# A change to a kernel

A Trainium2 kernel in Tile. Each change is traced through the code before it is run; then its result is given, and at the end why.

## The inputs

From the reference program:

~~~python
kernel_name = 'mk_adj_resnorm_d4_adj_128_351ec7'
~~~

The reference program's inputs, by name, type and shape:

~~~text
x: float32 [4096, 128]
adj: float32 [4096, 4096]
L0_gnn_W: float32 [128, 128]
L0_gnn_a: float32 [256, 1]
L1_gnn_W0: float32 [3, 128, 256]
L1_gnn_b0: float32 [256]
L1_gnn_W1: float32 [3, 256, 128]
L1_gnn_b1: float32 [128]
L2_gnn_weight: float32 [128, 128]
L2_gnn_att_src: float32 [1, 4, 32]
L2_gnn_att_dst: float32 [1, 4, 32]
L2_gnn_bias: float32 [128]
L3_gnn_W_self: float32 [128, 128]
L3_gnn_W_neigh: float32 [128, 128]
~~~

## The kernel

This version passes the check below. Parts that the changes do not touch are left out, as marked.

~~~python
from collections import deque
from contextlib import ExitStack
import numpy as np
import concourse.bass as bass
import concourse.tile as tile
from concourse import mybir
from concourse.masks import make_identity
from concourse._compat import with_exitstack
F32 = mybir.dt.float32
BF16 = mybir.dt.bfloat16
I32 = mybir.dt.int32
AF = mybir.ActivationFunctionType
ALU = mybir.AluOpType
AX = mybir.AxisListType
PSUM = bass.MemoryType.PSUM
P = 128
IB = 512
TB = IB // P
WB = 2 * IB
OWN = 704
# ... lines 21 to 25 left out
def adj_resnorm_d4(ctx: ExitStack, tc: tile.TileContext, x_in, xT_in, adj, adjT, w0g, w0gT, a0, w1a, b1a,
                   w1b, b1b, w2, w2T, att_src, att_dst, b2, w3s, w3n, out):
    nc = tc.nc
    N, F = x_in.shape
    NT = N // P
    NB = N // IB
    NW = N // WB
    HID = w1a.shape[2]
    HH = HID // P
    H = att_src.shape[1]
    FO = F // H
    const = ctx.enter_context(tc.tile_pool(name="const", bufs=1))
    state = ctx.enter_context(tc.tile_pool(name="state", bufs=1))
    small = ctx.enter_context(tc.tile_pool(name="small", bufs=3))
    def load_const(src, shape, name):
        t = const.tile(shape, F32, name=name)
        nc.scalar.dma_start(t, src)
        return t
    x = state.tile([P, NT, F], F32, name="x")
# ... lines 45 to 48 left out
    for g in range(NB):
        nc.scalar.dma_start(xT[:, g * IB:(g + 1) * IB], xT_in[:, g * IB:(g + 1) * IB])
    B1A = load_const(b1a, [P, HH], "B1A")
    B1B = load_const(b1b, [P, 1], "B1B")
    W2 = load_const(w2, [P, F], "W2")
    ATS = load_const(att_src.rearrange("o h f -> (h f) o"), [P, 1], "ATS")
    ATD = load_const(att_dst.rearrange("o h f -> (h f) o"), [P, 1], "ATD")
    B2R = load_const(b2.to_broadcast([P, F]), [P, F], "B2R")
    W2S = const.tile([P, F + H], F32, name="W2S")
    nc.scalar.dma_start(W2S[:, 0:F], w2T)
    W3 = const.tile([P, 2, F], F32, name="W3")
    nc.scalar.dma_start(W3[:, 0, :], w3n)
    nc.scalar.dma_start(W3[:, 1, :], w3s)
    ident = const.tile([P, P], F32, name="ident")
    make_identity(nc, ident)
    eps = const.tile([P, 1], F32, name="eps")
    nc.vector.memset(eps, LN_EPS)
    ones = const.tile([P, 1], F32, name="ones")
    nc.vector.memset(ones, 1.0)
    rdeg = const.tile([P, NT], F32, name="rdeg")
# ... lines 69 to 75 stand in the diff
    def later_constants(psum, name):
        with tc.tile_pool(name="setup", bufs=1) as pool:
            att = pool.tile([P, 2, H], F32, name="att")
            nc.vector.memset(att, 0.0)
            for h in range(H):
                hp = slice(h * FO, (h + 1) * FO)
                nc.vector.tensor_copy(att[hp, 0, h:h + 1], ATS[hp, :])
                nc.vector.tensor_copy(att[hp, 1, h:h + 1], ATD[hp, :])
            nc.vector.memset(WD, 0.0)
            pw = psum.tile([P, 2, H], F32, name=name)
            nc.tensor.matmul(pw, W2, att.rearrange("p s h -> p (s h)"), start=True, stop=True)
            nc.vector.tensor_copy(W2S[:, F:F + H], pw[:, 0, :])
            for part in range(3):
                nc.vector.tensor_copy(WD[:, 32 * part:32 * part + H], pw[:, 1, :])
            rows = pool.tile([96, H], F32, name="rows")
            nc.vector.tensor_reduce(rows, ident[0:96, :].rearrange("p (q c) -> p c q", q=4)[:, 0:H, 0:3], AX.X, ALU.add)
            nc.vector.tensor_copy(selD, rows[:, :, None].to_broadcast([96, H, P]))
            nc.vector.tensor_tensor(W3[:, 1, :], W3[:, 1, :], ident, ALU.add)
# ... lines 94 to 98 left out
    def chunk(pool, src, ib, c, name="chunk"):
        t = pool.tile([P, TB, IB], F32, name=name)
        nc.sync.dma_start(t, src[ib, c])
        return t
# ... lines 103 to 111 left out
    def normalize(r, g):
        tb = slice(g * TB, (g + 1) * TB)
        s = small.tile([P, TB], F32, name="rstd")
        nc.scalar.activation(s, mv[:, tb, 1], AF.Sqrt, bias=eps)
        nc.vector.reciprocal(s, s)
        for k in range(TB):
            nc.vector.tensor_scalar(r[:, k, :], r[:, k, :], mv[:, g * TB + k, 0:1], s[:, k:k + 1],
                                    op0=ALU.subtract, op1=ALU.mult)
    def normalize_x(g, pool, name):
        normalize(x[:, g * TB:(g + 1) * TB, :], g)
        p = transpose4(pool, name, lambda k: x[:, g * TB + k, :])
        nc.scalar.copy(xT[:, g * IB:(g + 1) * IB], p.rearrange("p k i -> p (k i)"))
    def layer0_general(ps_acc, ps_tr, ps_mm):
        nc.scalar.dma_start(xT, xT_in)
        nc.scalar.dma_start(x, x_in.rearrange("(t p) f -> p t f", p=P))
        with tc.tile_pool(name="g0", bufs=1) as l0:
            hw = state.tile([P, NT, F], F32, name="hw", tag="v")
            ep = l0.tile([P, N], F32, name="ep")
            em = l0.tile([P, N], F32, name="em")
            with tc.tile_pool(name="g0a", bufs=2) as l0a, tc.tile_pool(name="g0ld", bufs=4) as ld:
                u = l0a.tile([P, NT, 2], F32, name="u", bufs=1)
                for g in range(NB):
                    blk = slice(g * IB, (g + 1) * IB)
                    pT = ps_acc.tile([P, IB], F32, name="pacc")
                    nc.tensor.matmul(pT, W0, xT[:, blk], start=True, stop=True)
                    hwT = l0a.tile([P, IB], F32, name="hwT")
                    nc.scalar.copy(hwT, pT)
# ... lines 139 to 147 left out
                up = l0a.tile([P, NT, 2, 3], BF16, name="up", bufs=1)
                un = l0a.tile([P, NT, 2, 3], BF16, name="un", bufs=1)
# ... lines 150 to 155 left out
                sel = l0a.tile([6, 2, P], F32, name="sel", bufs=1)
                nc.vector.memset(sel, 0.0)
                nc.vector.memset(sel[0:3, 0, :], 1.0)
                nc.vector.tensor_scalar(sel[:, 1, :], sel[:, 0, :], -1.0, 1.0, op0=ALU.mult, op1=ALU.add)
                for ib in range(NB):
                    pe = ps_acc.tile([6, IB], F32, name="pacc")
                    for c in range(NB):
                        a = chunk(ld, adjT, ib, c)
# ... lines 164 to 167 left out
                        for k in range(TB):
# ... lines 169 to 171 left out
                            nc.tensor.matmul(pe, un[:, jt].rearrange("p s t -> p (s t)"), neg[:, k, :],
                                             start=False, stop=jt == NT - 1)
                    parts = l0a.tile([6, IB], F32, name="parts")
                    nc.scalar.copy(parts, pe)
                    for s, e in ((0, ep), (1, em)):
                        pb = ps_mm.tile([P, IB], F32, name="pmm")
                        nc.tensor.matmul(pb, sel[:, s, :], parts, start=True, stop=True)
                        blk = e[:, ib * IB:(ib + 1) * IB]
                        nc.scalar.copy(blk, pb)
                        nc.vector.scalar_tensor_tensor(blk, blk, ALPHA, blk, op0=ALU.mult, op1=ALU.max)
                lo = l0a.tile([P, 2], F32, name="lo", bufs=1)
# ... lines 183 to 185 left out
                for e in (ep, em):
                    nc.vector.tensor_scalar(e, e, lo[:, 0:1], GAP, op0=ALU.subtract, op1=ALU.add)
            with tc.tile_pool(name="g0r", bufs=2) as l0r:
                for t in range(NT):
                    a = l0r.tile([P, N], F32, name="arow")
                    nc.sync.dma_start(a.rearrange("p (w i) -> p w i", w=NW), adj[:, t // 2, :, t % 2, :].rearrange("w p i -> p w i"))
# ... lines 192 to 194 left out
                    nc.vector.scalar_tensor_tensor(s, a, 0.0, ep, op0=ALU.is_gt, op1=ALU.mult)
                    for h in range(4):
                        q = slice(h * N // 4, (h + 1) * N // 4)
                        sn = l0r.tile([P, N // 4], F32, name="sn")
                        nc.vector.scalar_tensor_tensor(sn, a[:, q], 0.0, em[:, q], op0=ALU.is_lt, op1=ALU.mult)
                        nc.vector.tensor_tensor_reduce(s[:, q], s[:, q], sn, 1.0, 0.0, ALU.add, ALU.max,
                                                       accum_out=mq[:, h:h + 1])
# ... lines 202 to 204 left out
                    nc.scalar.activation(s, s, AF.Exp, bias=m, accum_out=z)
                    nc.vector.reciprocal(z, z)
                    nc.vector.tensor_mul(s, s, a)
                    gT = l0r.tile([P, NT, P], F32, name="gT", bufs=1)
                    po = ps_acc.tile([P, F], F32, name="pacc")
                    for g in range(NB):
                        p = transpose4(ps_tr, "ptr", lambda k: s[:, (g * TB + k) * P:(g * TB + k + 1) * P])
                        nc.scalar.copy(gT[:, g * TB:(g + 1) * TB, :], p)
                    for jt in range(NT):
                        nc.tensor.matmul(po, gT[:, jt, :], hw[:, jt, :], start=jt == 0, stop=jt == NT - 1)
                    nc.vector.scalar_tensor_tensor(x[:, t, :], po, z, x[:, t, :], op0=ALU.mult, op1=ALU.add)
                    stats(x[:, t, :], t)
            for g in range(NB):
                normalize_x(g, ps_tr, "ptr")
    def layer0(ld, ps_acc, ps_tr, ps_mm):
        with tc.tile_pool(name="l0", bufs=1) as l0, tc.tile_pool(name="l0w", bufs=2) as l0w, \
                tc.tile_pool(name="l0k", bufs=3) as l0k, \
                tc.tile_pool(name="ps_den", bufs=2, space=PSUM) as ps_den:
            hw = state.tile([P, NT, F], F32, name="hw", tag="v")
            numT = state.tile([P, N], F32, name="numT", tag="yn")
            edges = xT
            u = l0.tile([P, NT, 2], F32, name="u")
            both = l0.tile([P, NT, 32], BF16, name="both")
            xp = l0.tile([P, NT, 32], BF16, name="xp")
# ... lines 229 to 274 left out
            def product(p, j, a, first, last):
                for k in range(TB):
                    nc.tensor.matmul(p, hw[:, j * TB + k, :], a[:, k, :], start=first and k == 0,
                                     stop=last and k == TB - 1)
# ... lines 279 to 283 left out
            def add(i, p, pe):
                for acc, part in ((numT, p), (edges, pe)):
                    blk = acc[:, i * IB:(i + 1) * IB]
# ... lines 287 to 296 left out
            for i in range(NB):
# ... lines 298 to 303 left out
                for n, j in enumerate(order):
# ... lines 305 to 309 left out
                    own = a
# ... lines 311 to 327 left out
                parts = l0w.tile([P, IB], F32, name="parts")
                nc.scalar.copy(parts, pe)
                sums = columns(parts)
                nc.vector.tensor_copy(e[:, tb], sums[:, :, 0])
                nc.vector.tensor_copy(den[:, tb], sums[:, :, 1])
                nc.vector.scalar_tensor_tensor(e[:, tb], e[:, tb], ALPHA, e[:, tb], op0=ALU.mult, op1=ALU.max)
                nc.vector.tensor_scalar(xe[:, tb], e[:, tb], -E_MAX, E_MAX, op0=ALU.max, op1=ALU.min)
                nc.scalar.activation(xe[:, tb], xe[:, tb], AF.Exp)
                nc.vector.tensor_mul(hw[:, tb, :], hw[:, tb, :], xe[:, tb][:, :, None].to_broadcast([P, TB, F]))
                split3(xp[:, tb, :], 3, xe[:, tb])
                nc.vector.tensor_copy(both[:, tb, 3:6], xp[:, tb, 3:6])
                rest = (i, p, pe, own, pos)
            last = NB * NB
            nc.vector.tensor_reduce(bad[:, last:last + 1], e, AX.X, ALU.max)
            nc.vector.tensor_scalar(bad[:, last:last + 1], bad[:, last:last + 1], E_MAX, None, op0=ALU.is_gt)
            nc.vector.tensor_reduce(bad[:, last + 1:last + 2], e, AX.X, ALU.min)
            nc.vector.tensor_scalar(bad[:, last + 1:last + 2], bad[:, last + 1:last + 2], -E_MAX, None, op0=ALU.is_lt)
            def finish(i):
                tb = slice(i * TB, (i + 1) * TB)
                nc.vector.tensor_add(den[:, tb], columns(edges[:, i * IB:(i + 1) * IB])[:, :, 1], den[:, tb])
                z = small.tile([P, TB], F32, name="z")
                nc.vector.tensor_scalar_max(z, den[:, tb], 1e-27)
                nc.vector.reciprocal(z, z)
                nc.vector.scalar_tensor_tensor(z, den[:, tb], 0.0, z, op0=ALU.is_gt, op1=ALU.mult)
                q = transpose4(ps_tr, "ptr", lambda k: numT[:, (i * TB + k) * P:(i * TB + k + 1) * P])
                for k in range(TB):
                    t = i * TB + k
                    nc.vector.scalar_tensor_tensor(x[:, t, :], q[:, k, :], z[:, k:k + 1], x[:, t, :],
                                                   op0=ALU.mult, op1=ALU.add)
                    stats(x[:, t, :], t)
                normalize_x(i, ps_tr, "ptr")
            finished = []
            todo = []
            late = [lambda: diagonal(*rest), lambda: above(NB - 3, kept[NB - 3]), lambda: above(NB - 2, kept[NB - 2])]
            late_done = [[NB - 1], [NB - 3], [NB - 2]]
            for i in range(NB - 3):
                p = None
                for j in range(i + 3, NB):
                    a = chunk(ld, adjT, i, j)
                    if p is None:
                        p = ps_acc.tile([P, IB], F32, name="pacc")
                        pe = ps_den.tile([P, IB], F32, name="pden")
                    edge_sums(pe, masks(a), j, xp, j == i + 3, j == NB - 1)
                    product(p, j, a, j == i + 3, j == NB - 1)
                    if i == 0 and j == i + 3:
                        late.pop(0)()
                        todo += late_done.pop(0)
                    elif todo:
                        finished.append(todo.pop(0))
                        finish(finished[-1])
                add(i, p, pe)
                todo.append(i)
                if late:
                    late.pop(0)()
                    todo += late_done.pop(0)
            for i in todo:
                finish(i)
                finished.append(i)
            total = small.tile([P, 2], F32, name="total")
            nc.vector.tensor_reduce(total[:, 0:1], bad, AX.X, ALU.add)
# ... lines 388 to 392 left out
    def network(usual):
        with ExitStack() as whole:
            enter = lambda **kw: whole.enter_context(tc.tile_pool(reuse_waits="tile", **kw))
            with ExitStack() as first, ExitStack() as l1h_pool:
                ps_acc, ps_tr, ps_mm = [first.enter_context(tc.tile_pool(name=n, bufs=2, space=PSUM, reuse_waits="tile"))
                                        for n in ("ps_acc", "ps_tr", "ps_mm")]
                if not usual:
                    layer0_general(ps_acc, ps_tr, ps_mm)
                    finished = list(range(NB))
                ld = enter(name="ld", bufs=5)
                if usual:
                    finished = layer0(ld, ps_acc, ps_tr, ps_mm)
                dv = state.tile([96, N], BF16, name="dv")
                l1w = enter(name="l1w", bufs=2)
                l1h = l1h_pool.enter_context(tc.tile_pool(name="l1h", bufs=1, reuse_waits="tile"))
# ... lines 408 to 411 left out
                def elu(dst, p, bias):
                    r = l1w.tile([P, IB], F32, name="elu_r")
                    n = l1w.tile([P, IB], F32, name="elu_n")
                    nc.scalar.activation(r, p, AF.Relu, bias=bias)
                    nc.vector.tensor_scalar(n, p, bias, 0.0, op0=ALU.add, op1=ALU.min)
                    nc.scalar.activation(n, n, AF.Exp)
                    nc.vector.scalar_tensor_tensor(dst, n, -1.0, r, op0=ALU.add, op1=ALU.add)
                def propagate(stationary, order=range(NB), beside=None):
                    for ib in range(NB):
                        p = ps_acc.tile([P, IB], F32, name="pacc")
                        for n, c in enumerate(order):
                            a = chunk(ld, adjT, ib, c)
                            for k in range(TB):
                                nc.tensor.matmul(p, stationary(c * TB + k), a[:, k, :], start=n == 0 and k == 0,
                                                 stop=n == NB - 1 and k == TB - 1)
                            if beside and n == 0:
                                beside(p, ib)
                        yield ib, slice(ib * IB, (ib + 1) * IB), p
                t1 = state.tile([P, NT, F], F32, name="t1", tag="yn")
# ... lines 431 to 436 left out
                for ib, blk, p in propagate(lambda jt: x[:, jt, :], finished):
                    nc.scalar.copy(t1T[:, blk], p)
                    q = transpose4(ps_tr, "ptr", lambda k: t1T[:, (ib * TB + k) * P:(ib * TB + k + 1) * P])
                    nc.vector.tensor_copy(t1[:, ib * TB:(ib + 1) * TB, :], q)
                v = state.tile([P, NT, F], F32, name="v")
                for ib, blk, p in propagate(lambda jt: t1[:, jt, :]):
                    t2T = l1w.tile([P, IB], F32, name="t2T")
                    nc.vector.scalar_tensor_tensor(t2T, p, 2.0, xT[:, blk], op0=ALU.mult, op1=ALU.subtract)
                    for hh in range(HH):
                        ph = ps_mm.tile([P, IB], F32, name="pmm")
                        for k, r in enumerate((xT[:, blk], t1T[:, blk], t2T)):
                            nc.tensor.matmul(ph, W1A[:, k, hh * P:(hh + 1) * P], r, start=k == 0, stop=k == 2)
                        elu(hT[:, hh, blk], ph, B1A[:, hh:hh + 1])
# ... lines 450 to 455 left out
                w = state.tile([P, NT, F], F32, name="w", tag="yn")
# ... lines 457 to 460 left out
                for ib, blk, p in propagate(lambda jt: v[:, jt, :], beside=times_w1):
                    lvT = l1w.tile([P, IB], F32, name="t2T")
                    nc.scalar.copy(lvT, p)
# ... lines 464 to 466 left out
                    for hh in range(HH):
                        nc.tensor.matmul(ph, wd[:, hh, :], hT[:, hh, blk], start=hh == 0, stop=hh == HH - 1)
                    nc.scalar.copy(h0T[:, blk], ph)
            ps_nd = enter(name="ps_nd", bufs=1, space=PSUM)
            ps_a = [enter(name="ps_a", bufs=1, space=PSUM)]
            ps_p = enter(name="ps_p", bufs=1, space=PSUM)
            ps_x = enter(name="ps_x", bufs=1, space=PSUM)
            hc = state.tile([P, NT, H, FO], F32, name="hc", tag="v")
            y = xT.rearrange("p (t f) -> p t f", f=F)
            first_sums = ExitStack()
            ps_first = first_sums.enter_context(tc.tile_pool(name="ps_first", bufs=1, space=PSUM, reuse_waits="tile"))
            l2w = enter(name="l2w", bufs=1)
            def block_end(ib, p):
# ... lines 480 to 487 stand in the diff
                for t in range(ib * TB, (ib + 1) * TB):
                    stats(x[:, t, :], t)
                s = small.tile([P, TB], F32, name="rstd")
                m = small.tile([P, TB], F32, name="mean")
                nc.scalar.activation(s, mv[:, tb, 1], AF.Sqrt, bias=eps)
                nc.vector.reciprocal(s, s)
                nc.vector.scalar_tensor_tensor(m, mv[:, tb, 0], -1.0, s, op0=ALU.mult, op1=ALU.mult)
                for k in range(TB):
                    r = x[:, ib * TB + k, :]
                    nc.scalar.activation(r, r, AF.Identity, bias=m[:, k:k + 1], scale=s[:, k:k + 1])
                yield
                yield
                q = transpose4(ps_x, "px", lambda k: x[:, ib * TB + k, :])
                nc.scalar.copy(xT[:, blk], q.rearrange("p k i -> p (k i)"))
                nc.gpsimd.tensor_tensor(x[:, tb, :], x[:, tb, :], B2R[:, None, :].to_broadcast([P, TB, F]), ALU.add)
                yield
                yield
                for half in range(2):
                    two = slice(ib * TB + 2 * half, ib * TB + 2 * half + 2)
                    pn = ps_x.tile([P, 2, F + H], F32, name="px")
                    for k in range(2):
                        t = ib * TB + 2 * half + k
                        nc.tensor.matmul(pn[:, k, :], xT[:, t * P:(t + 1) * P], W2S, start=True, stop=True)
                    nc.scalar.activation(cs[:, two, :], pn[:, :, F:F + H], AF.Exp, scale=0.2)
                    nc.scalar.activation(es[:, two, :], pn[:, :, F:F + H], AF.Exp, scale=0.8)
                    for k in range(2):
                        t = ib * TB + 2 * half + k
                        nc.vector.tensor_mul(hc[:, t], pn[:, k, 0:F].rearrange("p (h f) -> p h f", f=FO),
                                             cs[:, t, :][:, :, None].to_broadcast([P, H, FO]))
                    yield
            def block_targets(ib):
# ... lines 519 to 574 stand in the diff
                        self.den = self.sums.tile([P, IB], F32, name="den")
# ... lines 576 to 586 stand in the diff
                        nc.scalar.copy(self.nd[:, int(is_den), :], acc)
                def finish(self):
                    q = transpose4(ps_x, "px", lambda k: self.nd[:, 1, k * P:(k + 1) * P])
                    yield
                    rd = small.tile([P, TB, 4], F32, name="rd")
                    nc.vector.reciprocal(rd, q.rearrange("p k (g f) -> p k g f", f=FO)[:, :, :, 0])
# ... lines 593 to 613 stand in the diff
                    for t in range(b * TB, (b + 1) * TB):
                        stats(x[:, t, :], t)
                    sj = s[:, j * TB:(j + 1) * TB]
                    nc.scalar.activation(sj, mv[:, b * TB:(b + 1) * TB, 1], AF.Sqrt, bias=eps)
                    yield
                    nc.vector.reciprocal(sj, sj)
                    for half in range(2):
                        q = ps_x.tile([P, 2, 2, F], F32, name="px")
                        for k in range(2):
                            nc.tensor.matmul(q[:, k].rearrange("p s f -> p (s f)"), xb[:, 2 * half + k, :],
                                             W3.rearrange("p s f -> p (s f)"), start=True, stop=True)
                        for k in range(2):
                            t = b * TB + 2 * half + k
                            scale = sj[:, 2 * half + k:2 * half + k + 1]
# ... lines 628 to 645 stand in the diff
                    if last:
                        layer3_out(ib)
                    yield True
            def layer3_out(ib):
                q = transpose4(ps_x, "px", lambda k: acc3[:, (ib * TB + k) * P:(ib * TB + k + 1) * P])
                o = l2w.tile([P, TB, F], F32, name="o", tag="tau", bufs=3)
                for k in range(TB):
                    t = ib * TB + k
                    nc.vector.scalar_tensor_tensor(o[:, k, :], q[:, k, :], rdeg[:, t:t + 1], x[:, t, :],
                                                   op0=ALU.mult, op1=ALU.add)
                    stats(o[:, k, :], t)
                normalize(o, ib)
                nc.scalar.dma_start(out[ib * IB:(ib + 1) * IB, :].rearrange("(k p) f -> p k f", p=P), o)
            acc3 = state.tile([P, N], F32, name="acc3", tag="yn")
            with tc.manual_schedule(engines={mybir.EngineType.PE, mybir.EngineType.DVE, mybir.EngineType.Activation,
                                             mybir.EngineType.Pool}):
# ... lines 662 to 675 stand in the diff
                        if r is not None or queue[0].gi_frame is not None:
# ... lines 677 to 762 stand in the diff
        network(False)
def kernel(x, adj, L0_gnn_W, L0_gnn_a, L1_gnn_W0, L1_gnn_b0, L1_gnn_W1, L1_gnn_b1, L2_gnn_weight,
           L2_gnn_att_src, L2_gnn_att_dst, L2_gnn_bias, L3_gnn_W_self, L3_gnn_W_neigh):
    import concourse.bacc as bacc
    from concourse.bass_utils import run_bass_kernel_spmd
    x, adj = np.asarray(x), np.asarray(adj)
    def blocks(v, rows, cols):
        return v.reshape(v.shape[0] // rows, rows // P, P, v.shape[1] // cols, cols).transpose(3, 0, 2, 1, 4)
    column_blocks = lambda v: np.asarray(v).reshape(-1, P).T
    host = {
        "x": x, "xT": x.T, "adj": blocks(adj, 2 * P, 2 * IB), "adjT": blocks(adj.T, IB, IB),
        "w0g": L0_gnn_W, "w0gT": np.asarray(L0_gnn_W).T, "a0": column_blocks(L0_gnn_a),
        "w1a": L1_gnn_W0, "b1a": column_blocks(L1_gnn_b0), "w1b": L1_gnn_W1, "b1b": column_blocks(L1_gnn_b1),
# ... lines 776 to 780 left out
    for name, value in host.items():
        v = np.ascontiguousarray(value)
        arrays[f"in_{name}"] = v
        args.append(nc.dram_tensor(f"in_{name}", v.shape, mybir.dt.from_np(v.dtype), kind="ExternalInput").ap())
    args.append(nc.dram_tensor("out_0", x.shape, mybir.dt.from_np(x.dtype), kind="ExternalOutput").ap())
# ... lines 786 to 789 left out
~~~

## The check

Each version is built for the chip and then run in the instruction-level simulator with its race detector on. The run must end, and the outputs must be finite and agree with the reference within bounds. A version can fail by a data race, a semaphore race, a deadlock, NaN or inf, wrong values, a read of memory that it has not written, or a refusal by the build. The simulator fills memory that was never written with NaN and refuses most reads of bytes that still belong to an earlier tile. Tile gives a tile its slot at its first write; tiles of one tag take their slots in the order in which the code first writes them, while other ready work may be reordered; a deadlock over slots is found when the kernel is built.

## Change 1, to the kernel above

~~~diff
--- before.py
+++ after.py
@@ -69,7 +69,7 @@
     mv = const.tile([P, NT, 2], F32, name="mv")
     es = const.tile([P, NT, H], F32, name="es")
     cs = const.tile([P, NT, H], F32, name="cs")
-    deg = const.tile([P, NT, NW], F32, name="deg")
+    deg = const.tile([P, NT, NW + 1], F32, name="deg")
     flag = const.tile([1, 1], I32, name="flag")
     WD = const.tile([P, 96], F32, name="WD")
     selD = const.tile([96, H, P], BF16, name="selD")
@@ -480,8 +480,14 @@
                 blk = slice(ib * IB, (ib + 1) * IB)
                 tb = slice(ib * TB, (ib + 1) * TB)
                 oT = l1w.tile([P, IB], F32, name="t2T")
+                r = l1w.tile([P, IB], F32, name="elu_r")
+                n = l1w.tile([P, IB], F32, name="elu_n")
                 nc.vector.tensor_add(oT, p, h0T[:, blk])
-                elu(oT, oT, B1B)
+                nc.vector.tensor_scalar(n, oT, B1B, 0.0, op0=ALU.add, op1=ALU.min)
+                nc.scalar.activation(n, n, AF.Exp)
+                nc.scalar.activation(r, oT, AF.Relu, bias=B1B)
+                yield
+                nc.vector.scalar_tensor_tensor(oT, n, -1.0, r, op0=ALU.add, op1=ALU.add)
                 yield
                 q = transpose4(ps_x, "px", lambda k: oT[:, k * P:(k + 1) * P])
                 nc.vector.tensor_add(x[:, tb, :], q, x[:, tb, :])
@@ -519,56 +525,77 @@
                 blk = slice(ib * IB, (ib + 1) * IB)
                 pd = ps_x.tile([96, IB], F32, name="px")
                 nc.tensor.matmul(pd, WD, xT[:, blk], start=True, stop=True)
-                d = l1w.tile([96, IB], F32, name="elu_r")
-                nc.scalar.activation(d, pd, AF.Exp, scale=-0.8)
-                nc.scalar.copy(dv[:, blk], d)
-                yield
-                yield
-                nc.vector.tensor_sub(d, d, dv[:, blk])
-                nc.scalar.copy(dv[32:64, blk], d[32:64, :])
-                nc.scalar.copy(dv[64:96, blk], d[64:96, :])
-                yield
-                nc.vector.tensor_sub(d[64:96, :], d[64:96, :], dv[64:96, blk])
-                nc.scalar.copy(dv[64:96, blk], d[64:96, :])
+                nc.scalar.activation(pd, pd, AF.Exp, scale=-0.8)
+                nc.scalar.copy(dv[:, blk], pd)
+                yield
+                yield
+                nc.vector.tensor_sub(pd, pd, dv[:, blk])
+                nc.scalar.copy(dv[32:64, blk], pd[32:64, :])
+                nc.scalar.copy(dv[64:96, blk], pd[64:96, :])
+                yield
+                nc.vector.tensor_sub(pd[64:96, :], pd[64:96, :], dv[64:96, blk])
+                nc.scalar.copy(dv[64:96, blk], pd[64:96, :])
                 yield
             def weights(nt, head, den):
                 return cs[:, nt, head:head + 1].to_broadcast([P, FO]) if den else hc[:, nt, head, :]
-            class Heads:
-                def __init__(self, mp, hp):
-                    self.mp, self.hp = mp, hp
+            class Pass:
+                def __init__(self, blocks, heads):
+                    self.blocks, self.heads = blocks, heads
+                    self.parts = [(h, b) for h in heads for b in blocks]
+                    self.wide = len(blocks) == 2
+                    self.mp, self.half = blocks[0] // 2, blocks[0] % 2
                     self.D, self.made = None, 0
-                    self.sums = ps_first if (mp, hp) == (0, 0) else ps_nd
+                    self.sums = ps_nd
                 def load(self, nt):
-                    if nt % 2 == 0:
-                        self.a2 = ld.tile([P, 2, WB], F32, name="chunk")
-                        nc.sync.dma_start(self.a2, adj[self.mp, nt // 2])
-                    a = self.a2[:, nt % 2, :]
-                    ap = ps_a[nt % len(ps_a)].tile([P, WB], F32, name="a")
-                    nc.scalar.activation(ap, a, AF.Copy, accum_out=deg[:, nt, self.mp:self.mp + 1])
+                    if self.wide:
+                        if nt % 2 == 0:
+                            self.a2 = ld.tile([P, 2, WB], F32, name="chunk")
+                            nc.sync.dma_start(self.a2, adj[self.mp, nt // 2])
+                        a = self.a2[:, nt % 2, :]
+                        ap = ps_a[nt % len(ps_a)].tile([P, WB], F32, name="a")
+                    else:
+                        if nt % 4 == 0:
+                            self.a2 = ld.tile([P, 2, WB], F32, name="chunk").rearrange("p r (t i) -> p r t i", t=2)
+                            for r in range(2):
+                                nc.sync.dma_start(self.a2[:, r], adj[self.mp, nt // 2 + r, :, :, self.half * IB:(self.half + 1) * IB])
+                        if nt % 2 == 0:
+                            self.ap2 = ps_a[nt // 2 % 2].tile([P, WB], F32, name="a").rearrange("p (t i) -> p t i", t=2)
+                        a = self.a2[:, nt // 2 % 2, nt % 2, :]
+                        ap = self.ap2[:, nt % 2, :]
+                    s = self.mp + (0 if self.wide else self.half)
+                    nc.scalar.activation(ap, a, AF.Copy, accum_out=deg[:, nt, s:s + 1])
                     return a, ap
-                def targets(self, mbs=range(2)):
+                def targets(self, parts=range(4)):
                     if self.D is None:
-                        self.D = l2w.tile([P, 2, 2, IB], F32, name="D", bufs=2)
-                    for mb in mbs:
-                        for h in range(2):
-                            d = ps_x.tile([P, IB], F32, name="px")
-                            nc.tensor.matmul(d, selD[:, 2 * self.hp + h, :],
-                                             dv[:, self.mp * WB + mb * IB:self.mp * WB + (mb + 1) * IB],
-                                             start=True, stop=True)
-                            nc.scalar.copy(self.D[:, h, mb, :], d)
-                            self.made += 1
-                            yield
+                        self.D = l2w.tile([P, 4, IB], F32, name="D", bufs=2)
+                    for q in parts:
+                        head, block = self.parts[q]
+                        d = ps_x.tile([P, IB], F32, name="px")
+                        nc.tensor.matmul(d, selD[:, head, :], dv[:, block * IB:(block + 1) * IB], start=True, stop=True)
+                        nc.scalar.copy(self.D[:, q, :], d)
+                        self.made += 1
+                        yield
                 def step(self, nt, a, ap):
                     assert self.made == 4
-                    tau = l2w.tile([P, 2, WB], F32, name="tau", bufs=3)
-                    tau2 = l2w.tile([P, 2, WB], F32, name="tau2", bufs=3)
-                    for h in range(2):
-                        nc.vector.scalar_tensor_tensor(tau[:, h, :], self.D[:, h].rearrange("p b i -> p (b i)"),
-                                                       es[:, nt, 2 * self.hp + h:2 * self.hp + h + 1], ap,
-                                                       op0=ALU.max, op1=ALU.mult)
-                    nc.vector.tensor_tensor(tau2[:, 0, 0:OWN], tau[:, 0, 0:OWN], ap[:, 0:OWN], ALU.mult)
-                    nc.gpsimd.tensor_tensor(tau2[:, 0, OWN:WB], tau[:, 0, OWN:WB], a[:, OWN:WB], ALU.mult)
-                    nc.gpsimd.tensor_tensor(tau2[:, 1, :], tau[:, 1, :], a, ALU.mult)
+                    tau = l2w.tile([P, 4, IB], F32, name="tau", bufs=3)
+                    tau2 = l2w.tile([P, 4, IB], F32, name="tau2", bufs=3)
+                    n = 2 if self.wide else 1
+                    flat = lambda t: t.rearrange("p q i -> p (q i)")
+                    for q in range(0, 4, n):
+                        head = self.parts[q][0]
+                        nc.vector.scalar_tensor_tensor(flat(tau[:, q:q + n]), flat(self.D[:, q:q + n]),
+                                                       es[:, nt, head:head + 1], ap, op0=ALU.max, op1=ALU.mult)
+                    if self.wide:
+                        t, t2 = flat(tau), flat(tau2)
+                        nc.vector.tensor_tensor(t2[:, 0:OWN], t[:, 0:OWN], ap[:, 0:OWN], ALU.mult)
+                        nc.gpsimd.tensor_tensor(t2[:, OWN:WB], t[:, OWN:WB], a[:, OWN:WB], ALU.mult)
+                        nc.gpsimd.tensor_tensor(t2[:, WB:2 * WB], t[:, WB:2 * WB], a, ALU.mult)
+                    else:
+                        own = OWN // 2
+                        rep = lambda v, q: v[:, None, :].to_broadcast([P, q, v.shape[1]])
+                        nc.vector.tensor_tensor(tau2[:, 0:2, 0:own], tau[:, 0:2, 0:own], rep(ap[:, 0:own], 2), ALU.mult)
+                        nc.gpsimd.tensor_tensor(tau2[:, 0:2, own:IB], tau[:, 0:2, own:IB], rep(a[:, own:IB], 2), ALU.mult)
+                        nc.gpsimd.tensor_tensor(tau2[:, 2:4, :], tau[:, 2:4, :], rep(a, 2), ALU.mult)
                     return tau, tau2
                 def product(self, is_den, nt, r):
                     if nt == 0 and is_den:
@@ -576,11 +603,9 @@
                     elif nt == 0:
                         self.num = self.sums.tile([P, IB], F32, name="num")
                     acc = self.den if is_den else self.num
-                    for h in range(2):
-                        for mb in range(2):
-                            q = 32 * (2 * h + mb)
-                            nc.tensor.matmul(acc[q:q + 32, :], weights(nt, 2 * self.hp + h, is_den),
-                                             r[:, h, mb * IB:(mb + 1) * IB], start=nt == 0, stop=nt == NT - 1)
+                    for q, (head, _) in enumerate(self.parts):
+                        nc.tensor.matmul(acc[32 * q:32 * q + 32, :], weights(nt, head, is_den), r[:, q, :],
+                                         start=nt == 0, stop=nt == NT - 1)
                     if nt == NT - 1:
                         if is_den:
                             self.nd = l2w.tile([P, 2, IB], F32, name="nd")
@@ -593,21 +618,19 @@
                     yield
                     q = transpose4(ps_x, "px", lambda k: self.nd[:, 0, k * P:(k + 1) * P])
                     yield
-                    z = l2w.tile([P, TB, 2, 2, FO], F32, name="z")
-                    nc.vector.tensor_mul(z.rearrange("p k h b f -> p (k h b) f"),
-                                         q.rearrange("p k (g f) -> p (k g) f", f=FO),
+                    z = l2w.tile([P, TB, 4, FO], F32, name="z")
+                    nc.vector.tensor_mul(z.rearrange("p k q f -> p (k q) f"), q.rearrange("p k (g f) -> p (k g) f", f=FO),
                                          rd.rearrange("p k g -> p (k g)")[:, :, None].to_broadcast([P, TB * 4, FO]))
-                    for mb in range(2):
-                        xb = x[:, (2 * self.mp + mb) * TB:(2 * self.mp + mb + 1) * TB,
-                               2 * self.hp * FO:(2 * self.hp + 2) * FO].rearrange("p k (h f) -> p k h f", f=FO)
-                        eng = nc.vector if (self.mp, self.hp) == (NW - 1, H // 2 - 1) else nc.gpsimd
-                        eng.tensor_tensor(xb, z[:, :, :, mb, :], xb, ALU.add)
+                    n, f = len(self.blocks), slice(self.heads[0] * FO, (self.heads[-1] + 1) * FO)
+                    for i, b in enumerate(self.blocks):
+                        xb = x[:, b * TB:(b + 1) * TB, f].rearrange("p k (h f) -> p k h f", f=FO)
+                        eng = nc.vector if self is passes[-1] else nc.gpsimd
+                        eng.tensor_tensor(xb, z.rearrange("p k (h b) f -> p k h b f", b=n)[:, :, :, i, :], xb, ALU.add)
                     yield
-            def layer3_blocks(mp):
+            def layer3_blocks(blocks):
                 yield
                 s = small.tile([P, 2 * TB], F32, name="rstd2")
-                for j in range(2):
-                    b = 2 * mp + j
+                for j, b in enumerate(blocks):
                     q = transpose4(ps_x, "px", lambda k: x[:, b * TB + k, :])
                     xb = l2w.tile([P, TB, P], F32, name="xb", tag="z")
                     nc.scalar.copy(xb, q)
@@ -628,18 +651,21 @@
                             nc.scalar.activation(y[:, t, :], q[:, k, 0, :], AF.Copy, scale=scale)
                             nc.scalar.activation(x[:, t, :], q[:, k, 1, :], AF.Copy, scale=scale)
                         yield
-            def layer3_product(mp):
+            def layer3_product(blocks):
+                first, last = blocks[0] == 0, blocks[-1] == NB - 1
                 for ib in range(NB):
                     blk = slice(ib * IB, (ib + 1) * IB)
-                    last = mp == NW - 1
-                    p = (ps_nd.tile([P, IB], F32, name="num") if last and ib % 2 else ps_p.tile([P, IB], F32, name="pp"))
-                    for c in range(2):
-                        a = chunk(ld, adjT, ib, 2 * mp + c)
+                    if ib % 2 and len(blocks) == 1:
+                        p = ps_nd.tile([P, IB], F32, name="num") if last else ps_x.tile([P, IB], F32, name="px")
+                    else:
+                        p = ps_p.tile([P, IB], F32, name="pp")
+                    for c in blocks:
+                        a = chunk(ld, adjT, ib, c)
                         for k in range(TB):
-                            nc.tensor.matmul(p, y[:, (2 * mp + c) * TB + k, :], a[:, k, :],
-                                             start=c == 0 and k == 0, stop=c == 1 and k == TB - 1)
-                            yield c == 1 and k == TB - 1
-                    if mp == 0:
+                            end = c == blocks[-1] and k == TB - 1
+                            nc.tensor.matmul(p, y[:, c * TB + k, :], a[:, k, :], start=c == blocks[0] and k == 0, stop=end)
+                            yield end
+                    if first:
                         nc.scalar.copy(acc3[:, blk], p)
                     else:
                         nc.vector.tensor_add(acc3[:, blk], p, acc3[:, blk])
@@ -662,14 +688,13 @@
                 chains = deque()
                 pieces = deque()
                 behind = deque()
-                passes = [Heads(mp, hp) for mp in range(NW) for hp in range(H // 2)]
+                passes = [Pass([2 * mp, 2 * mp + 1], [2 * hp, 2 * hp + 1]) for mp in range(NW - 1) for hp in range(H // 2)]
+                passes += [Pass([b], list(range(H))) for b in range(NB - 2, NB)]
+                passes[0].sums = ps_first
                 held = NT - 2 * TB
-                todo = deque((heads, nt) for nt in range(held) for heads in passes[0:2])
-                todo += [(heads, nt) for heads in passes[0:2] for nt in range(held, NT)]
-                todo += [(heads, nt) for heads in passes[2:] for nt in range(NT)]
-                steps = len(todo)
+                todo = deque((p, nt) for nt in range(NT) for p in passes[0:2])
+                todo += [(p, nt) for p in passes[2:] for nt in range(NT)]
                 ahead = passes[0].load(0)
-                credit = 0.0
                 def one(queue):
                     while queue:
                         r = next(queue[0], None)
@@ -677,86 +702,101 @@
                             return r
                         queue.popleft()
                     return True
-                def start_product(mp):
-                    pieces.append(layer3_product(mp))
+                def start_product(blocks):
+                    pieces.append(layer3_product(blocks))
                     return
                     yield
-                def products():
-                    if len(behind) > 1:
-                        heads, nt, tau, _ = behind[-2]
-                        heads.product(True, nt, tau)
-                    if len(behind) > 2:
-                        heads, nt, _, tau2 = behind.popleft()
-                        heads.product(False, nt, tau2)
-                        if nt == NT - 1:
-                            if heads is passes[0]:
-                                first_sums.close()
-                                ps_a.append(enter(name="ps_a2", bufs=1, space=PSUM))
-                            chains.append(heads.finish())
-                            if heads.hp == H // 2 - 1:
-                                chains.append(layer3_blocks(heads.mp))
-                                chains.append(start_product(heads.mp))
                 def step():
                     nonlocal ahead
-                    heads, nt = todo.popleft()
-                    tau, tau2 = heads.step(nt, *ahead)
+                    this, nt = todo.popleft()
+                    tau, tau2 = this.step(nt, *ahead)
                     if nt == NT - 1:
-                        later = passes.index(heads) + 2
+                        later = passes.index(this) + 2
                         if later < len(passes):
                             chains.append(passes[later].targets())
-                    if todo and not (todo[0][1] == nt and heads is passes[0]):
+                    if todo and not (todo[0][1] == nt and this is passes[0]):
                         ahead = todo[0][0].load(todo[0][1])
-                    behind.append((heads, nt, tau, tau2))
-                    products()
-                ready = 0
+                    behind.append((this, nt, tau, tau2))
+                def num(this, nt, tau2):
+                    this.product(False, nt, tau2)
+                    if nt == NT - 1 and this is not passes[-1]:
+                        if this is passes[0]:
+                            first_sums.close()
+                            ps_a.append(enter(name="ps_a2", bufs=1, space=PSUM))
+                        chains.append(this.finish())
+                        if this.heads[-1] == H - 1:
+                            chains.append(layer3_blocks(this.blocks))
+                            chains.append(start_product(this.blocks))
+                def products():
+                    if len(behind) > 2:
+                        this, nt, _, tau2 = behind.popleft()
+                        num(this, nt, tau2)
+                    for this, nt, tau, _ in behind:
+                        this.product(True, nt, tau)
+                    this, nt, _, tau2 = behind.popleft()
+                    num(this, nt, tau2)
                 for ib in range(NB):
                     early = ib == 1
                     p = ps_nd.tile([P, IB], F32, name="num") if early else ps_p.tile([P, IB], F32, name="pp")
+                    ready = 0
                     for c in range(NB):
                         a = chunk(ld, adjT, ib, c)
                         for k in range(TB):
                             nc.tensor.matmul(p, w[:, c * TB + k, :], a[:, k, :], start=c == 0 and k == 0,
                                              stop=c == NB - 1 and k == TB - 1)
-                            if (c, k) == (NB - 1, TB - 1):
-                                chains.append(block_end(ib, p))
-                                if ib < NB - 1:
-                                    chains.append(block_targets(ib))
-                                if ib < 2:
-                                    chains += [heads.targets([ib]) for heads in passes[0:2]]
-                            if k % 2:
+                            if k % 2 and (c, k) != (NB - 1, TB - 1):
                                 one(chains)
-                        if c == 3:
-                            ready = ib * TB
-                        for _ in range(int(ib > 2 or (ib, c) == (2, NB - 1)) + int(ib > 2 and c == NB - 1)):
-                            if todo[0][1] < min(ready, held):
-                                step()
+                        ready = (ib if c >= 3 else ib - 1) * TB
+                        end = c == NB - 1
+                        if end:
+                            chains.append(block_end(ib, p))
+                            if ib < NB - 1:
+                                chains.append(block_targets(ib))
+                            if ib < 2:
+                                chains += [this.targets(range(ib, 4, 2)) for this in passes[0:2]]
+                        steps = ib >= 2 and end or ib > 2 and c % 2 or ib > 4 and c == 4
+                        if steps and todo[0][1] < min(ready, held):
+                            step()
+                            if end:
+                                one(chains)
+                            step()
+                            products()
+                        elif end:
+                            one(chains)
                 while chains:
+                    one(chains)
+                    step()
                     one(chains)
                     one(chains)
                     step()
+                    products()
                 chains.append(block_targets(NB - 1))
+                credit = 0.0
                 while todo:
+                    one(chains)
                     step()
-                    credit = min(credit + 1.3, 2.0) if pieces else 0.0
-                    while credit >= 1.0:
+                    if todo[0][0] is passes[1] and todo[0][1] == NT - 1:
+                        for _ in range(4):
+                            one(chains)
+                    one(chains)
+                    step()
+                    products()
+                    credit = min(credit + 2.67, 4.0) if pieces else 0.0
+                    while credit >= 1.0 and pieces:
                         credit -= 1.0
                         if one(pieces):
                             credit = 0.0
-                    one(chains)
-                heads, nt, _, tau2 = behind.popleft()
-                heads.product(False, nt, tau2)
-                heads, nt, tau, tau2 = behind.popleft()
-                heads.product(True, nt, tau)
-                heads.product(False, nt, tau2)
+                this, nt, _, tau2 = behind.popleft()
+                num(this, nt, tau2)
                 nc.vector.tensor_reduce(rdeg, deg, AX.X, ALU.add)
                 nc.vector.tensor_scalar_max(rdeg, rdeg, 1.0)
                 nc.vector.reciprocal(rdeg, rdeg)
-                for chain in (heads.finish(), layer3_blocks(NW - 1)):
+                for chain in (this.finish(), layer3_blocks(this.blocks)):
                     for _ in chain:
                         one(pieces)
                 while pieces:
                     one(pieces)
-            for _ in layer3_product(NW - 1):
+            for _ in layer3_product(this.blocks):
                 pass
     network(True)
     with tc.If(nc.values_load(flag[0:1, 0:1], min_val=0, max_val=P) != 0):
~~~

### Trace

1. The hunks, in order.
 - `deg` gains a column.
 - `block_end` inlines ELU with an extra `yield` (tags t2T, elu_r, elu_n).
 - `block_targets` works in place in the `px` PSUM tile instead of in `d`.
 - `Heads` becomes `Pass`: narrow passes take one block and all heads. `load`, `targets`, `step`, `product` and `finish` are rewritten (tags chunk, a, D, tau, tau2, num, den, z).
 - `layer3_blocks` and `layer3_product` take a block list, and odd `ib` of a one-block product uses `num` or `px`.
 - The schedule is rewritten: two steps per trip, `products()`, credit 2.67, and a new tail.

2. Sizes. The pair steps in the `ib` loop are one at ib 2, four each (odd c) for ib 3 to 7, and three more at c==4 for ib 5 to 7. That makes 24 pairs if NB is 8. `held = NT - 2 * TB` is then 32 - 8 = 24, so NB=8, NT=32, NW=4 and H=4 are consistent. Passes 0 to 5 are wide (blocks [0,1], [2,3], [4,5], two each), pass 6 is block [6] and pass 7 is block [7].

3. `deg`: wide passes use columns 0 to 2, and narrow ones use mp=3 plus half, so 3 and 4. NW+1=5 columns are all covered by passes 0, 2, 4, 6, 7, with the hp=1 passes rewriting the same values. This closes.

4. `block_targets`: `nc.vector.tensor_sub(pd, pd, dv[:, blk])` has one PSUM input and one SBUF input and writes fp32 to PSUM. The Trainium skill allows one PSUM tensor input on VectorE and 4-byte PSUM writes. `pd` holds the single `px` slot over its yields. Other `px` users at that time sit in the same `chains` queue, which `one` serves head first, so none is emitted in between.

5. `step` slots: `behind` keeps one entry after `products()`, and two steps add two, so three tau2 tiles are live against bufs=3. The tile displaced by the next trip had its `num` call emitted in the preceding `products()`. This holds.

6. Narrow `load`: `ps_a[nt // 2 % 2]` needs two pools. `ps_a2` is appended when pass 0 ends, before pass 6. Each nt fills one 2 KiB half of the pair, and `adj[..., half*IB:(half+1)*IB]` is [P,2,512], matching `self.a2[:, r]`. GpSimd reads only `a`, `tau` and SBUF outputs, so it has no PSUM operand.

7. Is the data of the last blocks ready? `block_end` has 8 yields. One is taken in the last ib trip, and three per trip of `while chains` take the rest, during nt 24, 25 and 26. `hc` of nt 28 to 31 is therefore written before those steps are emitted. Closed.

8. The `px` product tile. `ps_x` has bufs=1. In `layer3_product([6])`, `last` is false, so odd ib takes `ps_x.tile([P, IB], F32, name="px")`. It is filled by four matmuls with a yield after each, and read by the `acc3` add only after the fourth. Can another `px` writer be emitted between its first and fourth matmul? PE is in `tc.manual_schedule(engines={mybir.EngineType.PE, ...`, so its instructions follow code order. Such a writer would wait for a release that sits behind it on PE. The counts must decide.

9. Chain timing. A pass's last `num` falls in the first trip (k=0) of the following pass, since global step counts are even and one entry stays in `behind`. `finish` has 4 yields; `layer3_blocks` has 1 + 3 per block. From pass 2 on, each trip makes two `one(chains)` calls:
 - Pass 6: `passes[7].targets()` (4 yields) takes k=0,1. `finish` of pass 5 takes k=2,3. `layer3_blocks([4,5])` has 7 yields, taking k=4,5,6 and the first call of k=7. The second call of k=7 runs `start_product`.
 - So the product [4,5] begins at k=7 of pass 6.

10. Credit. Each wide ib has 8 matmuls. Trip one: 2.67, two pieces. Trip two: 3.34, three. Trip three: 3.01, three, the last returning True, and credit becomes 0. That is three trips per ib and 24 for the product. Pass 6 supplies k=7 to 15 (9 trips, three ib); pass 7 supplies k=0 to 14 (15 trips, five ib). Earlier products do not back up: product [0,1] starts at k=9 of pass 2 and ends at k=0 of pass 4, and [2,3] runs from k=7 of pass 4 to k=14 of pass 5.

11. Pass 7. `finish` of pass 6 takes k=1,2, `layer3_blocks([6])` takes k=3,4, and product [6] is queued at k=5 behind [4,5]. At k=15 the first `one(pieces)` does the last `acc3` add of [4,5], pops it, and emits matmul 0 of product [6], ib 0. The second emits matmul 1. Credit is 0.67 and `todo` is empty. Product [6] is nearly all left for the tail.

12. The tail: `for chain in (this.finish(), layer3_blocks(this.blocks)):` with one `one(pieces)` per yield.
 - finish yield 1 (den transpose into `px`): piece ib 0, matmul 2, in `pp`.
 - yield 2 (reciprocal): matmul 3 of ib 0.
 - yield 3 (num transpose into `px`): the ib 0 add, then ib 1 opens `px` and emits matmul 0. It waits for `nc.vector.tensor_mul(z...` to read the older `q`. That DVE instruction depends on no later PE work, so this wait ends.
 - yield 4: ib 1 matmul 1.
 - layer3_blocks yield 1: ib 1 matmul 2.
 - Next comes `q = transpose4(ps_x, "px", lambda k: x[:, b * TB + k, :])`, before matmul 3 of ib 1.

13. Finding: those transposes need the only `px` slot. It belongs to `p` of ib 1 until `nc.vector.tensor_add(acc3[:, blk], p, acc3[:, blk])` has read it. That add needs matmul 3, which is emitted only at the next `one(pieces)`, after the transposes in PE's code order. PE waits for DVE, and DVE waits for a matmul behind PE's own wait. This is a cycle.

14. Could the count be off by a piece? For ib 1 to escape, its `px` span would have to lie between two `px` uses. At the tail, one piece is emitted per yield and a `px` span lasts four yields. Pass 7's `finish` and `layer3_blocks` write `px` at gaps of two or three yields, up to its halves. With about thirty matmuls still queued, a crossing follows for small shifts too. During pass 7 itself `chains` is empty once product [6] is queued, so no crossing arises there.

15. Remaining places. `layer3_product([7])` runs after `pieces` drains and uses `num`, whose earlier tile was already copied to `nd`. The `z`/`xb` tag keeps code order. No other fault appears.

16. Weighing: the slot cycle in `px` at the tail follows from the emission order for every input and is met when the schedule is built. No earlier race or unwritten read was found. The forecast is a deadlock over the single `px` slot between product [6] and the last `layer3_blocks`.

Verdict before the run: it deadlocks (chance of passing: 8 in 100).

### Result

The version deadlocked.

~~~text
DeadlockException: Deadlock detected!
Tile nd_5687 (needed by I-5688, InstTensorCopy from kernel.py::612) is waiting for a slot of tag 'nd' (without tag= or offset=, a tile's tag is its name) of pool 'l2w' (bufs=1); all of that tag's slots are held by nd_5681.
Tile chunk_5897 (needed by I-5898, InstDMACopy from kernel.py::553) is waiting for a slot of tag 'chunk' (without tag= or offset=, a tile's tag is its name) of pool 'ld' (bufs=5); all of that tag's slots are held by chunk_5669, chunk_5721, chunk_5766, chunk_5809, chunk_5854.
Tile px_5711 (needed by I-5712, InstMatmult from kernel.py::574) is waiting for a slot of tag 'px' (without tag= or offset=, a tile's tag is its name) of pool 'ps_x' (bufs=1); all of that tag's slots are held by px_5699.
If the tiles on a line above must be live at the same time, raise bufs= for their tag or give some of them another tag.
  line 826, in kernel: with tile.TileContext(nc) as tc:
~~~

## Trying a fix

The message's `nd` line: `nd_5687`, first written by the copy at 612, waits for the only slot, held by `nd_5681`. The new `todo` interleaves passes 0 and 1 to nt 31, and `products()` emits both dens before pass 0's num. ACT therefore gets pass 1's den copy before pass 0's num copy, which the first tile's release needs through `finish`. The `px` and `chunk` waits follow likely from that stall. Pass 0 must finish before pass 1's den copy. Running nt 24 to 31 of pass 0 first supplies this without 4 KiB more SBUF per partition. The same slip stands where step 13 places it: the product of block 6 holds `px` across yields while `layer3_blocks` needs it; `pp` has no such rival.

~~~diff
--- before.py
+++ after.py
@@ -656,6 +656,6 @@
                 for ib in range(NB):
                     blk = slice(ib * IB, (ib + 1) * IB)
-                    if ib % 2 and len(blocks) == 1:
-                        p = ps_nd.tile([P, IB], F32, name="num") if last else ps_x.tile([P, IB], F32, name="px")
+                    if ib % 2 and last:
+                        p = ps_nd.tile([P, IB], F32, name="num")
                     else:
                         p = ps_p.tile([P, IB], F32, name="pp")
@@ -693,5 +693,6 @@
                 passes[0].sums = ps_first
                 held = NT - 2 * TB
-                todo = deque((p, nt) for nt in range(NT) for p in passes[0:2])
+                todo = deque((p, nt) for nt in range(held) for p in passes[0:2])
+                todo += [(p, nt) for p in passes[0:2] for nt in range(held, NT)]
                 todo += [(p, nt) for p in passes[2:] for nt in range(NT)]
                 ahead = passes[0].load(0)
~~~

Pass 0's `finish` is now emitted through its four yields before pass 1's last den copy. The risk is readiness: `block_end` of block 7 must write `es` for nt 28 before pass 0's step 28. Its eighth segment comes just before that step, so this holds. `passes[2].targets()` still completes before pass 2. No tile grows. Left-out lines and a further hidden fault remain possible, but the counts favour a pass. Chance of passing: 85 in 100.

The patched version passed the check.

The run confirms that the `nd` cycle is gone for the check; the patched version was not run on a chip. The patch cures it, giving up interleaving and shared `adj` loads for nt 24 to 31 of passes 0 and 1. A second `nd` slot is another place. "The same slip stands" is false: the tail's eight yields take only pieces of product [4,5]. The `px` hunk alone was not run.

## Why change 1 failed

The deciding rule: tag `nd` of `l2w` has bufs=1, and under `manual_schedule` each listed engine keeps code order, so neither an access to one pass's `nd` tile nor anything which that access waits for may depend on work behind the next pass's first write to its own. Here pass 0's num copy stood behind pass 1's den copy on ACT.

In the original kernel `todo` ran nt 24 to 31 of pass 0 before those of pass 1. Their last den products lay eight steps apart, which left room for pass 0's `finish`.

On a chip. The build stops while the instructions are being ordered, so no program exists and nothing reaches a chip.

The trace in hindsight. The forecast was right, but by a wrong cause: the trace never examined `nd`.

False steps:
- 3, "with the hp=1 passes rewriting the same values": pass 1 shares pass 0's loads and writes no `deg`; this does no harm.
- 9, "A pass's last `num` falls in the first trip (k=0) of the following pass": pass 0's falls in its own last trip, beside pass 1's last den. This hid the fault. Its last line is false too: product [4,5] is queued at k=7 of pass 6 but begins at k=9, behind [2,3].
- 10, "24 for the product": `yield True` ends every ib, so the add takes a trip and resets credit. Four trips per ib make 32; [0,1] ends at k=8 of pass 4, [2,3] at k=8 of pass 6.
- 11 to 14 and 16: product [4,5] starts at k=9 of pass 6 and has 19 pieces left at the tail. The tail's eight yields take only its pieces, so "ib 1 opens `px`" is false there.
- 15, "No other fault appears".

The patched version has no `px` branch. In it product [4,5] starts at k=7 of pass 6 and still has 16 pieces left at the tail, so the eight yields would not reach product [6] either. By these counts the hunk that removes that branch removes no fault, and gives up its second accumulator for product [6]. No run tested that branch with the `nd` fault cured.

To carry over. When a reordered schedule lets two interleaved passes reach their last index in one trip, list every single-slot tile allocated at that index and check that none of the first tile's remaining accesses, nor anything they wait for, depends on work behind the second's first write on an engine kept in code order. Count every yield of a generator before placing its pieces in trips.
